# A change to a kernel

A Trainium2 kernel in Tile. Each change is traced through the code before it is run; then its result is given, and at the end why.

## The inputs

From the reference program:

~~~python
kernel_name = 'mk_recurrent_d1_jaxref_r4_cfdb0b'
_drawn_inputs = setup_inputs
def setup_inputs(seed: int=0):
    np.random.seed(seed)
    _w = jnp.asarray
    def _L0_attn_setup():
        import jax, jax.numpy as jnp
        import numpy as np
        B, T, D, H = (4, 512, 256, 16)
        HD = D // H
        def l2_norm(x, eps=1e-12):
            return x / jnp.maximum(jnp.linalg.norm(x, axis=-1, keepdims=True), eps)
        key = jax.random.key(seed)
        ks = jax.random.split(key, 11)
        std = 0.02
        w = lambda k, shape: jax.random.normal(k, shape, jnp.float32) * std
        return dict(x=jax.random.normal(ks[0], (B, T, D), jnp.float32), Wq=w(ks[1], (D, D)), Wk=w(ks[2], (D, D)), Wv=w(ks[3], (D, D)), Wgamma=w(ks[4], (D, H)), Wf1=w(ks[5], (D, HD)), Wf2=w(ks[6], (HD, D)), Wog1=w(ks[7], (D, HD)), Wog2=w(ks[8], (HD, D)), norm_w=jnp.ones((D,), jnp.float32), Wo=w(ks[9], (D, D)))
    _L0_attn_in = _L0_attn_setup()
    def _L0_ffn_setup():
        import jax, jax.numpy as jnp
        import numpy as np
        B, S, D = (2, 512, 256)
        E, K, DFF = (8, 2, 4 * 256)
        EPS_GATE = 1e-08
        EPS_LN = 1e-05
        key = jax.random.key(seed)
        ks = jax.random.split(key, 4)
        scaled = lambda k, shape, fan: jax.random.normal(k, shape, jnp.float32) / np.sqrt(fan).astype(np.float32)
        return {'x': jax.random.normal(ks[0], (B, S, D), jnp.float32), 'Wg': scaled(ks[1], (D, E), D), 'bg': jnp.zeros((E,), jnp.float32), 'W1': scaled(ks[2], (E, D, DFF), D), 'b1': jnp.zeros((E, DFF), jnp.float32), 'W2': scaled(ks[3], (E, DFF, D), DFF), 'b2': jnp.zeros((E, D), jnp.float32), 'gamma': jnp.ones((D,), jnp.float32), 'beta': jnp.zeros((D,), jnp.float32)}
    _L0_ffn_in = _L0_ffn_setup()
    _d = {'L0_attn_x': _L0_attn_in['x'], 'L0_attn_Wq': _L0_attn_in['Wq'], 'L0_attn_Wk': _L0_attn_in['Wk'], 'L0_attn_Wv': _L0_attn_in['Wv'], 'L0_attn_Wgamma': _L0_attn_in['Wgamma'], 'L0_attn_Wf1': _L0_attn_in['Wf1'], 'L0_attn_Wf2': _L0_attn_in['Wf2'], 'L0_attn_Wog1': _L0_attn_in['Wog1'], 'L0_attn_Wog2': _L0_attn_in['Wog2'], 'L0_attn_norm_w': _L0_attn_in['norm_w'], 'L0_attn_Wo': _L0_attn_in['Wo'], 'L0_ffn_Wg': _L0_ffn_in['Wg'], 'L0_ffn_bg': _L0_ffn_in['bg'], 'L0_ffn_W1': _L0_ffn_in['W1'], 'L0_ffn_b1': _L0_ffn_in['b1'], 'L0_ffn_W2': _L0_ffn_in['W2'], 'L0_ffn_b2': _L0_ffn_in['b2'], 'L0_ffn_gamma': _L0_ffn_in['gamma'], 'L0_ffn_beta': _L0_ffn_in['beta']}
    _x0 = _d['L0_attn_x']
    _d['L0_attn_x'] = jax.random.normal(jax.random.fold_in(jax.random.key(seed), 1), (8, 512, 256), dtype=_x0.dtype)
    del _x0
    return _d
def setup_inputs(seed=0):
    import zlib
    import numpy as np
    out = dict(_drawn_inputs(seed))
    spreads = {'L0_attn_norm_w': (1.0, 0.2),
     'L0_ffn_bg': (0.0, 0.1),
     'L0_ffn_b1': (0.0, 0.365),
     'L0_ffn_b2': (0.0, 0.1),
     'L0_ffn_gamma': (1.0, 0.2),
     'L0_ffn_beta': (0.0, 0.404)}
    factors = {'L0_attn_Wgamma': 8.0,
     'L0_attn_Wf1': 8.0,
     'L0_attn_Wf2': 8.0,
     'L0_attn_Wog1': 8.0,
     'L0_attn_Wog2': 8.0}
    for name, (base, spread) in spreads.items():
        noise = np.random.default_rng([zlib.crc32(name.encode()), seed]).standard_normal(out[name].shape)
        drawn = base * np.exp(spread * noise) if base else spread * noise
        out[name] = jnp.asarray(drawn.astype(out[name].dtype))
    for name, factor in factors.items():
        out[name] = (out[name] * factor).astype(out[name].dtype)
    return out
~~~

## The kernel

This version passes the check below. Parts that the changes do not touch are left out, as marked.

~~~python
from contextlib import ExitStack
from itertools import zip_longest
import concourse.bass as bass
import concourse.tile as tile
from concourse import mybir
from concourse.masks import make_identity
from concourse._compat import with_exitstack
F32 = mybir.dt.float32
I32 = mybir.dt.int32
AF = mybir.ActivationFunctionType
ALU = mybir.AluOpType
AX = mybir.AxisListType
PSUM = bass.MemoryType.PSUM
DRAM = bass.MemoryType.DRAM
P = 128
NB = 64
# ... lines 17 to 22 stand in the diff
def recurrent_attn_moe_kernel(
    ctx: ExitStack,
    tc: tile.TileContext,
    x: bass.AP,
    Wq: bass.AP,
    Wk: bass.AP,
    Wv: bass.AP,
    Wgamma: bass.AP,
    Wf1: bass.AP,
# ... lines 32 to 45 left out
):
    nc = tc.nc
    B, T, D = x.shape
    H = Wgamma.shape[1]
    HD = D // H
    E, _, DFF = W1.shape
    KD = D // P
    NF = DFF // P
    NTB = T // NB
    NP = B * NB // P
    NT = NTB * NP
    HP = P // HD
    SB = HB * HD
    NSB = P // SB
    NX = 2 * NT * P // TS + E - 1
    assert B * H == P and KD == 2 and 2 * NB == P and B * NB == 512 and NP == 4
    assert len(CS) == NTB and NSB <= 4 and 2 * SB <= P
    const = ctx.enter_context(tc.tile_pool(name="const", bufs=1))
    dram = ctx.enter_context(tc.tile_pool(name="dram", bufs=1, space=DRAM))
    ps_c = ctx.enter_context(tc.tile_pool(name="ps_c", bufs=1, space=PSUM))
    ps_p = ctx.enter_context(tc.tile_pool(name="ps_p", bufs=4, space=PSUM))
    def bank(name):
        return ps_p.tile([P, 512], F32, tag="ps", name=name)
    ident = const.tile([P, P], F32, name="ident")
# ... lines 70 to 72 left out
    ones = const.tile([P, P], F32, name="ones")
    nc.gpsimd.memset(ones, 1.0)
    upper = const.tile([P, P], F32, name="upper")
    nc.gpsimd.affine_select(
        upper, ones, pattern=[[1, P]], base=0, channel_multiplier=-1,
# ... lines 78 to 86 left out
    xs_dram = dram.tile([NX * TS, D], F32, name="xs_dram")
    y_dram = dram.tile([NX * TS, D], F32, name="y_dram")
    kqd_d, g_d, og_d, v_d, fq_d, pc_d, kt_d, ro_d, o_d = ([] for _ in range(9))
    for s, C in enumerate(CS):
        for to, shape, name in (
            (kqd_d, [3, P, HD, NB], "kqd"),
            (g_d, [P, NB], "g"),
            (og_d, [HD, B * NB], "og"),
            (v_d, [B // 2, NB, 2, D], "v"),
# ... lines 96 to 109 stand in the diff
    gam_sb = const.tile([P, D], F32, name="gam_sb")
    bet_sb = const.tile([P, D], F32, name="bet_sb")
    bg_sb = const.tile([P, E], F32, name="bg_sb")
    sp = ctx.enter_context(tc.tile_pool(name="inner", bufs=2))
    PC = ps_c.tile([P, 4, 4, P], F32, name="PC")
    nc.vector.memset(PC, 0.0)
    def rows_of(ap, s, bb):
        return ap.rearrange("(c bb) t d -> bb t c d", bb=2)[bb, s * NB : (s + 1) * NB]
    prologue = ctx.enter_context(ExitStack())
    tokens = prologue.enter_context(tc.tile_pool(name="tokens", bufs=1, side="right"))
    xn = tokens.tile([P, NT, D], F32, name="xn")
    b1T = tokens.tile([P, E * NF], F32, name="b1T")
    projecting = ExitStack()
    setup = projecting.enter_context(tc.tile_pool(name="setup", bufs=2, side="right"))
    def load_weight(name, w, n):
        t = setup.tile([P, KD, n], F32, name=name, bufs=1)
# ... lines 126 to 133 stand in the diff
        xt = xn[:, s * NP : (s + 1) * NP]
        mv = setup.tile([P, NP, 2], F32, name="mv")
        for n in range(NP):
            st = setup.tile([P, 6], F32, name="st", bufs=4)
            nc.vector.bn_stats(st, xt[:, n])
            nc.vector.bn_aggr(mv[:, n], st)
        rstd = setup.tile([P, NP], F32, name="rstd")
        nc.scalar.activation(rstd, mv[:, :, 1], AF.Sqrt, bias=eps)
        nc.vector.reciprocal(rstd, rstd)
        for n in range(NP):
            nc.vector.tensor_scalar(
                xt[:, n], xt[:, n], mv[:, n, 0:1], rstd[:, n : n + 1],
                ALU.subtract, ALU.mult,
# ... lines 147 to 153 stand in the diff
        )
    wf2_sb = setup.tile([HD, D], F32, name="wf2_sb", bufs=1)
# ... lines 156 to 166 stand in the diff
    zero = const.tile([P, D], F32, name="zero")
    nc.gpsimd.memset(zero, 0.0)
    pg = bank("pg")
    def transposed(s):
        xT = setup.tile([P, KD, B * NB], F32, name="xT")
        for j in range(KD):
            pt = bank("pt")
            for n in range(NP):
                nc.tensor.transpose(
                    pt[:, n * P : (n + 1) * P], xn[:, s * NP + n, j * P : (j + 1) * P], ident
                )
            nc.scalar.copy(xT[:, j], pt)
        return xT
    def logits(s, xT):
        for n in range(NP):
            for j in range(KD):
                nc.tensor.matmul(
                    pg[:, (s * NP + n) * E : (s * NP + n + 1) * E],
                    xT[:, j, n * P : (n + 1) * P],
                    wg_sb[:, j],
                    start=(j == 0),
                    stop=(j == KD - 1),
                )
    def project(s, xT):
# ... lines 191 to 229 left out
        for n in range(0, NP, 2):
            pv = bank("pv")
            for k in range(2):
                for j in range(KD):
                    nc.tensor.matmul(
# ... lines 235 to 238 left out
                        stop=(j == KD - 1),
# ... lines 240 to 242 left out
            for bb in range(2):
                nc.scalar.dma_start(
                    v_d[s][n : n + 2, :, bb].rearrange("c t d -> t c d"),
                    st[bb * NB : (bb + 1) * NB].rearrange("p (c d) -> p c d", c=2),
                )
# ... lines 248 to 261 stand in the diff
        step = 1
        while step < NT:
            t = gp.tile(shape, F32, tag="sums", name="sums", bufs=2)
            nc.vector.tensor_copy(t[:, :step], sums[-1][:, :step])
            nc.vector.tensor_tensor(
                t[:, step:], sums[-1][:, step:], sums[-1][:, : NT - step], ALU.add
            )
            sums.append(t)
            step *= 2
        upto = sums[-1]
        before = gp.tile(shape, F32, name="before")
        nc.vector.tensor_tensor(before, upto, both, ALU.subtract)
        pr = ps_p.tile([P, 512], F32, tag="ps", name="pr")
# ... lines 275 to 296 left out
        base = gp.tile([P, E], F32, name="base")
# ... lines 298 to 306 left out
        for i, hot in enumerate((hot1, hot2)):
            at = gp.tile(shape, F32, tag="sums", name="at", bufs=2)
# ... lines 309 to 324 left out
        NFREE = free.shape[1]
        nth = gp.tile([P, NFREE], I32, name="nth")
        nc.gpsimd.iota(nth, [[P, NFREE]], base=0, channel_multiplier=1)
        nthf = gp.tile([P, NFREE], F32, name="nthf")
        nc.vector.tensor_copy(nthf, nth)
        shape = [P, NFREE, E]
# ... lines 331 to 345 left out
        nc.gpsimd.iota(first, [[TS, NX]], base=0, channel_multiplier=0)
        firstf = gp.tile([P, NX], F32, name="firstf")
        nc.vector.tensor_copy(firstf, first)
        tiles = [P, NX, E]
        past = gp.tile(tiles, F32, name="past")
        nc.vector.tensor_tensor(
            past,
            firstf.unsqueeze(2).to_broadcast(tiles),
            end.unsqueeze(1).to_broadcast(tiles),
            ALU.is_ge,
        )
        which = gp.tile([P, NX], F32, name="which")
# ... lines 358 to 363 stand in the diff
        nc.vector.tensor_copy(numberf, number)
        nc.vector.tensor_tensor(
            past,
            which.unsqueeze(2).to_broadcast(tiles),
            numberf.unsqueeze(1).to_broadcast(tiles),
            ALU.is_equal,
        )
        pick = [P, NX, NF, E]
# ... lines 372 to 379 left out
    def gate(gp, pg):
        if True:
            shape = [P, NT, E]
            def wide(t):
# ... lines 384 to 431 left out
        for to, what in moves:
# ... lines 433 to 440 left out
    def op(size):
        return 0.08 + size / 960
    def fetch(s):
        raw = sp.tile([P, 3, HD, NB], F32, tag="raw", name="raw", bufs=1)
        nc.sync.dma_start(
            raw.rearrange("p n k t -> p n (k t)"), kqd_d[s].rearrange("n p k t -> p n (k t)")
        )
        g = sp.tile([P, NB], F32, name="g")
        nc.sync.dma_start(g, g_d[s])
        made[s] = raw, g
    def turn_keys(s):
        raw, g = made[s]
        X = sp.tile([P, 3, NB, HD], F32, name="X", bufs=1)
        for m in (0, 2, 1):
            nc.scalar.copy(X[:, m], raw[:, m].rearrange("p k t -> p t k"))
        sq = scratch([NB, HD], "scratch_q", NB * HD)
        nc.scalar.activation(sq, X[:, 0], AF.Square)
        made[s] = X, g, sq
    def scratch(shape, tag, room):
        t = sp.tile([P, room], F32, tag=tag, name=tag, bufs=1)
        size = 1
        for m in shape:
            size *= m
        axes = "abcd"[: len(shape)]
        return t[:, :size].rearrange(
            f"p ({' '.join(axes)}) -> p {' '.join(axes)}", **dict(zip(axes, shape))
        )
    def paired(one, other):
        for a, b in zip_longest(one, other, fillvalue=None):
            cost = 0.0
            for f in (a, b):
                if f is not None:
                    f()
                    cost += f.cost
            yield cost
    class Do:
        def __init__(self, cost, f, *args):
            self.cost, self.f, self.args = cost, f, args
        def __call__(self):
            self.f(*self.args)
    def fine(s):
        C = CS[s]
        n = NB // C
        W = C + HD
# ... lines 485 to 495 left out
        Z = sp.tile([P, n, C, W], F32, name="Z", bufs=3)
# ... lines 497 to 502 left out
        fq = sp.tile([P, HD, n, 2, C], F32, tag="raw", name="fq", bufs=1)
        A = sp.tile([P, n, C, C], F32, name="A", bufs=1)
        FA = sp.tile([P, 2 * B, n, 2 * C], F32, name="FA")
        PcF = sp.tile([P, 2 * B, n], F32, name="PcF")
        pcs = sp.tile([P, HD, n], F32, name="pcs")
        step = X.rearrange("p n (c i) k -> p n i c k", i=C)
        def product(m, i, upto, tag):
            pr = scratch([n, upto, HD], tag, NB * HD)
# ... lines 511 to 518 left out
        def reduce_one():
            if sums:
                to, pr = sums.pop(0)
                nc.vector.tensor_reduce(to, pr, AX.X, ALU.add)
        for i in range(C):
            if i:
                nc.vector.tensor_tensor(
# ... lines 526 to 528 left out
                    ALU.mult,
                )
                reduce_one()
                nc.vector.tensor_tensor(dec[:, :, i], dec[:, :, i - 1], dc[:, :, i], ALU.mult)
                pr = product(0, i, i, "scratch_a")
                reduce_one()
                sums.append((A[:, :, i, :i], pr))
            pr = product(1, i, i + 1, "scratch_q")
# ... lines 537 to 543 stand in the diff
            nc.vector.tensor_tensor(
                aq, X[:, m], dec.rearrange("p c i k -> p (c i) k"), ALU.mult
            )
            reduce_one()
            nc.scalar.copy(
                fq[:, :, :, m].rearrange("p k c i -> p c i k"),
# ... lines 550 to 569 stand in the diff
            nc.vector.tensor_tensor(
                pr,
                Z[:, :, l, l:].unsqueeze(2).to_broadcast([P, n, l, w]),
                A[:, :, l, :l].unsqueeze(3).to_broadcast([P, n, l, w]),
                ALU.mult,
# ... lines 575 to 588 stand in the diff
            yield Do(cost, product, l, w)
            yield Do(cost, add, l)
    def fine_cost(s):
        C = CS[s]
        n = NB // C
        return (
            8 * op(NB * HD)
            + C * op(n * HD)
# ... lines 597 to 632 stand in the diff
    def by_state(s, c):
        C = CS[s]
        FA, PcF = made[s][:2]
        S = now["S"]
        for m in range(4):
            for q in range(4):
                for b in range(NSB):
                    lo = b * SB
# ... lines 641 to 657 left out
    def store_chunks():
        for store in pending:
            store()
        pending.clear()
    def last(s, c):
        return s == NTB - 1 and c == NB // CS[s] - 1
    def add_v(s, c):
        C = CS[s]
        if c % 2 == 0:
            now["RO"] = cp[0].tile([P, 2, 2 * D], F32, name="RO")
        RO = now["RO"]
        ro = RO[:, c % 2]
        shape = "p (m b v) -> p m b v"
# ... lines 671 to 698 stand in the diff
                    )
    def renew():
        S = cp[0].tile([P, 4, 4, SB], F32, name="S")
        for h in range(HB):
            at = slice(h * HD, (h + 1) * HD)
            nc.vector.scalar_tensor_tensor(
                S.rearrange(flat)[:, :, at],
                p4.rearrange(flat)[:, :, at],
# ... lines 707 to 711 left out
        now["S"] = S
    def parts(s):
        n = NB // CS[s]
        if s < NTB - 2:
            return [(0, n)]
        if s == NTB - 2:
            return [(0, n // 2), (n // 2, n)]
        return [(0, n // 2), (n // 2, n * 3 // 4), (n * 3 // 4, n)]
# ... lines 720 to 765 stand in the diff
            w1 = mp.tile([P, KD, DFF], F32, name="w1")
# ... lines 767 to 775 stand in the diff
                xs, xs_dram[t * TS : (t + 1) * TS].rearrange("(n p) d -> p n d", p=P)
            )
            return xs
        def turn(xs):
            pt = bank("pt").rearrange("p (j t) -> p j t", j=KD)
            for j in range(KD):
                for n in range(TS // P):
                    nc.tensor.transpose(
                        pt[:, j, n * P : (n + 1) * P], xs[:, n, j * P : (j + 1) * P], ident
                    )
            xT = mp.tile([P, KD, TS], F32, name="xT_s")
# ... lines 787 to 797 stand in the diff
            hs = []
            for f in range(0, NF, 2):
                ph = bank("ph").rearrange("p (k t) -> p k t", k=2)
                h = mp.tile([P, 2, TS], F32, name="h", bufs=6)
                hs.append(h)
                for k in range(2):
                    for j in range(KD):
                        nc.tensor.matmul(
                            ph[:, k],
                            w1[:, j, (f + k) * P : (f + k + 1) * P],
                            xT[:, j],
                            start=(j == 0),
                            stop=(j == KD - 1),
                        )
                for k in range(2):
                    nc.scalar.activation(
# ... lines 814 to 821 stand in the diff
            if t + 1 < NX:
                xT = turn(xs)
# ... lines 824 to 830 stand in the diff
                        hs[f // 2][:, f % 2, n * P : (n + 1) * P],
                        w2[:, f],
                        start=False,
                        stop=(f == NF - 1),
# ... lines 835 to 859 stand in the diff
        nc.vector.bn_aggr(mv[:, i], st)
    def deviation(fp, mv):
        r = fp.tile([P, 2, NP], F32, name="r", bufs=4)
        nc.scalar.activation(r[:, 0], mv[:, :, 1], AF.Sqrt, bias=eps)
        yield 0.5
        nc.vector.reciprocal(r[:, 0], r[:, 0])
        nc.vector.scalar_tensor_tensor(r[:, 1], mv[:, :, 0], -1.0, r[:, 0], ALU.mult, ALU.mult)
        return r
    def normed(t, i, r):
# ... lines 869 to 900 stand in the diff
            for k in range(2):
                nc.tensor.matmul(
                    p2[:, k], og1[:, (i + k) * P : (i + k + 1) * P], wog2_sb, start=True, stop=True
                )
            sg = fp.tile([P, 2, D], F32, tag="half", name="sg", bufs=3)
# ... lines 906 to 926 stand in the diff
                nc.vector.tensor_tensor(o[:, i : i + 2], o[:, i : i + 2], sgs[i // 2], ALU.mult)
# ... lines 928 to 937 stand in the diff
            for k in range(2):
                for j in range(KD):
                    nc.tensor.transpose(pz[:, k, j], o[:, i + k, j * P : (j + 1) * P], ident)
            zT = fp.tile([P, 2, KD, P], F32, tag="half", name="zT", bufs=3)
            nc.scalar.copy(zT, pz)
            zTs.append(zT)
        yield 2.0
        for i in range(0, NP, 2):
            po = bank("po").rearrange("p (n d) -> p n d", n=2)
            for k in range(2):
                for j in range(KD):
                    nc.tensor.matmul(
                        po[:, k], zTs[i // 2][:, k, j], wo_sb[:, j],
                        start=(j == 0), stop=(j == KD - 1),
                    )
            nc.vector.tensor_tensor(g[:, i : i + 2], po, g[:, i : i + 2], ALU.mult)
# ... lines 954 to 964 stand in the diff
    nw_sb = setup.tile([P, KD], F32, name="nw_sb", bufs=1)
    for j in range(KD):
        nc.sync.dma_start(nw_sb[:, j : j + 1], norm_w[j * P : (j + 1) * P].unsqueeze(1))
    for j in range(KD):
        nc.vector.tensor_scalar_mul(wo_sb[:, j], wo_sb[:, j], nw_sb[:, j : j + 1])
    WAIT = "nothing to do yet"
    class Work:
        def __init__(self, lanes):
            self.lanes = lanes
            self.queue = []
            self.credit = 0.0
            self.turn = 0
        def spend(self, share):
            self.credit += share
            waiting = 0
            while self.queue and self.credit > 0 and waiting < self.lanes:
                self.turn = (self.turn + 1) % min(self.lanes, len(self.queue))
                cost = next(self.queue[self.turn], None)
                if cost is None:
                    self.queue.pop(self.turn)
                elif cost is WAIT:
                    waiting += 1
                else:
                    self.credit -= cost
                    waiting = 0
            if not self.queue or waiting:
                self.credit = 0.0
    def both(share, other):
        for _ in range(8):
            inner.spend(share / 8)
            beside.spend(other / 8)
    late = ExitStack()
    def everything_else():
        for s in range(1, NTB):
            xT = transposed(s)
            yield 1.0
            yield from project(s, xT)
        projecting.close()
        prologue.close()
        with tc.tile_pool(name="moe", bufs=2, side="right") as mp:
            yield from experts(mp)
# ... lines 1006 to 1062 stand in the diff
                if not last(s, c):
# ... lines 1064 to 1089 stand in the diff
    late.close()
_INS = [
    'L0_attn_x', 'L0_attn_Wq', 'L0_attn_Wk', 'L0_attn_Wv', 'L0_attn_Wgamma', 'L0_attn_Wf1',
    'L0_attn_Wf2', 'L0_attn_Wog1', 'L0_attn_Wog2', 'L0_attn_norm_w', 'L0_attn_Wo', 'L0_ffn_Wg',
# ... lines 1094 to 1096 left out
def kernel(**inputs):
# ... lines 1098 to 1104 left out
    for name in _INS:
        a = _np.ascontiguousarray(inputs[name])
        arrays[f"in_{name}_dram"] = a
        args.append(nc.dram_tensor(f"in_{name}_dram", a.shape, _mybir.dt.from_np(a.dtype), kind="ExternalInput").ap())
    for i, (shape, dtype) in enumerate(_OUTS):
        dt = _mybir.dt.from_np(_np.dtype(dtype))
        args.append(nc.dram_tensor(f"out_{i}_dram", shape, dt, kind="ExternalOutput").ap())
# ... lines 1112 to 1116 left out
~~~

## The check

Each version is built for the chip and then run in the instruction-level simulator with its race detector on. The run must end, and the outputs must be finite and agree with the reference within bounds. A version can fail by a data race, a semaphore race, a deadlock, NaN or inf, wrong values, a read of memory that it has not written, or a refusal by the build. The simulator fills memory that was never written with NaN and refuses most reads of bytes that still belong to an earlier tile. Tile gives a tile its slot at its first write; tiles of one tag take their slots in the order in which the code first writes them, while other ready work may be reordered; a deadlock over slots is found when the kernel is built.

## Change 1, to the kernel above

~~~diff
--- before.py
+++ after.py
@@ -17,6 +17,7 @@
 CS = [16, 16, 16, 16, 16, 16, 16, 16]
 HB = 4
 EARLY = 50.0
+LEAD = 10.0
 PART = 0.85
 TS = 256
 @with_exitstack
@@ -96,14 +97,16 @@
             (fq_d, [P, HD, 2 * NB], "fq"),
             (pc_d, [P, HD, NB // C], "pc"),
             (kt_d, [NB, P, HD], "kt"),
-            (ro_d, [B // 2, NB // C, 2 * C, 2 * D], "ro"),
-            (o_d, [P, NB, HD], "o"),
+            (ro_d, [B // 2, 2 * C, NB // C, 2 * D], "ro"),
+            (o_d, [NB, B, D], "o"),
         ):
             to.append(dram.tile(shape, F32, name=f"{name}_{s}"))
     share = const.tile([P, 2, NT], F32, name="share")
     slot = const.tile([P, 2, NT], I32, name="slot")
     free = const.tile([P, NX * TS // P - 2 * NT], I32, name="free")
     owner = const.tile([P, NX], I32, name="owner")
+    owned = const.tile([P, NX], F32, name="owned")
+    b2_sb = const.tile([E, D], F32, name="b2_sb")
     bias = const.tile([P, NX, NF], F32, name="bias")
     wo_sb = const.tile([P, KD, D], F32, name="wo_sb")
     wog2_sb = const.tile([HD, D], F32, name="wog2_sb")
@@ -126,8 +129,8 @@
         nc.sync.dma_start(t, w.rearrange("(j p) n -> p j n", p=P))
         return t
     def load_tokens(s):
-        for bb in range(2):
-            nc.sync.dma_start(
+        for bb, queue in enumerate((nc.sync, nc.scalar)):
+            queue.dma_start(
                 xn[bb * NB : (bb + 1) * NB, s * NP : (s + 1) * NP], rows_of(x, s, bb)
             )
     def norm(s):
@@ -147,7 +150,9 @@
             )
     wfg_sb = setup.tile([P, KD, 64 + HD], F32, name="wfg_sb", bufs=1)
     nc.gpsimd.memset(wfg_sb, 0.0)
-    load_tokens(0)
+    wg_sb = load_weight("wg_sb", Wg, E)
+    for s in range(NTB):
+        load_tokens(s)
     for lo, w in ((0, Wf1), (32, Wgamma), (64, Wog1)):
         nc.sync.dma_start(
             wfg_sb[:, :, lo : lo + HD], w.rearrange("(j p) n -> p j n", p=P)
@@ -156,11 +161,7 @@
     nc.sync.dma_start(wf2_sb, Wf2)
     wk_sb = load_weight("wk_sb", Wk, D)
     wq_sb = load_weight("wq_sb", Wq, D)
-    wg_sb = load_weight("wg_sb", Wg, E)
-    load_tokens(1)
     wv_sb = load_weight("wv_sb", Wv, D)
-    for s in range(2, NTB):
-        load_tokens(s)
     nc.sync.dma_start(bg_sb, bg.partition_broadcast(P))
     b1r = setup.tile([E * NF, P], F32, name="b1r", bufs=1)
     nc.sync.dma_start(b1r, b1.rearrange("e (f p) -> (e f) p", p=P))
@@ -248,14 +249,12 @@
             yield 1.8
     for s in range(NTB):
         norm(s)
-        xT = transposed(s)
-        logits(s, xT)
-        if s == 0:
-            for _ in project(s, xT):
-                pass
-            pb = bank("pb")
-            nc.tensor.transpose(pb[:, : E * NF], b1r, ident[: E * NF, : E * NF])
-            nc.vector.tensor_copy(b1T, pb[:, : E * NF])
+        logits(s, transposed(s))
+    for _ in project(0, transposed(0)):
+        pass
+    pb = bank("pb")
+    nc.tensor.transpose(pb[:, : E * NF], b1r, ident[: E * NF, : E * NF])
+    nc.vector.tensor_copy(b1T, pb[:, : E * NF])
     def route(gp, wide, hot1, hot2, both):
         shape = [P, NT, E]
         sums = [both]
@@ -358,6 +357,11 @@
         nc.vector.tensor_reduce(which, past, AX.X, ALU.add)
         nc.vector.tensor_scalar_min(which, which, float(E - 1))
         nc.vector.tensor_copy(owner, which)
+        lane = gp.tile([P, 1], I32, name="lane")
+        nc.gpsimd.iota(lane, [[1, 1]], base=0, channel_multiplier=1)
+        lanef = gp.tile([P, 1], F32, name="lanef")
+        nc.vector.tensor_copy(lanef, lane)
+        nc.vector.tensor_scalar(owned, which, lanef, None, ALU.is_equal)
         number = gp.tile([P, E], I32, name="number")
         nc.gpsimd.iota(number, [[1, E]], base=0, channel_multiplier=0)
         numberf = gp.tile([P, E], F32, name="numberf")
@@ -537,7 +541,6 @@
             sums.append((Z[:, :, : i + 1, i], pr))
             yield op(n * HD) + 5 * op(n * (i + 1) * HD)
         nc.vector.tensor_copy(pcs.rearrange("p k c -> p c k"), dec[:, :, C - 1])
-        nc.sync.dma_start(pc_d[s], pcs)
         reduce_one()
         for m, tag in ((0, "scratch_a"), (1, "scratch_o")):
             aq = scratch([NB, HD], tag, NB * HD)
@@ -550,20 +553,29 @@
                 aq.rearrange("p (c i) k -> p c i k", i=C),
             )
             yield 1.5 * op(NB * HD)
-        nc.sync.dma_start(fq_d[s], fq.rearrange("p k c a i -> p k (c a i)"))
-        nc.sync.dma_start(
-            FA.rearrange("p g c i -> p g (c i)"),
-            fq_d[s].rearrange("(g h) k x -> (h k) g x", h=HP),
-        )
-        nc.sync.dma_start(PcF, pc_d[s].rearrange("(g h) k c -> (h k) g c", h=HP))
-        if s + 1 < NTB:
-            fetch(s + 1)
-        made[s] = FA, PcF, Z, A
+        made[s] = FA, PcF, Z, A, fq, pcs
+    def hand_over(s, l):
+        C = CS[s]
+        if l == C - 2:
+            _, _, _, _, fq, pcs = made[s]
+            nc.sync.dma_start(fq_d[s], fq.rearrange("p k c a i -> p k (c a i)"))
+            nc.sync.dma_start(pc_d[s], pcs)
+        if l == C * 3 // 4:
+            FA, PcF = made[s][:2]
+            nc.sync.dma_start(
+                FA.rearrange("p g c i -> p g (c i)"),
+                fq_d[s].rearrange("(g h) k x -> (h k) g x", h=HP),
+            )
+            nc.sync.dma_start(PcF, pc_d[s].rearrange("(g h) k c -> (h k) g c", h=HP))
+            if s + 1 < NTB:
+                fetch(s + 1)
+        if l == C * 3 // 8 and s + 1 < NTB:
+            turn_keys(s + 1)
     def solve(s, lo, hi, tag):
         C = CS[s]
         n = hi - lo
         W = C + HD
-        Z, A = (t[:, lo:hi] for t in made[s][2:])
+        Z, A = (t[:, lo:hi] for t in made[s][2:4])
         kept = {}
         def product(l, w):
             pr = kept[l] = scratch([n, l, w], tag, NB * HD)
@@ -575,14 +587,14 @@
             )
         def add(l):
             nc.vector.tensor_tensor(Z[:, :, :l, l:], Z[:, :, :l, l:], kept.pop(l), ALU.add)
-            if l == C // 2 and lo == 0 and s + 1 < NTB:
-                turn_keys(s + 1)
+            if lo == 0:
+                hand_over(s, l)
             if l == 1 and hi == NB // C:
                 nc.sync.dma_start(
                     kt_d[s].rearrange("t p k -> p t k"),
                     made[s][2].rearrange("p c j w -> p (c j) w")[:, :, C:],
                 )
-                load_chunks(s, 0)
+                solved.append(s)
         for l in range(C - 1, 0, -1):
             w = W - l
             cost = op(n * l * w)
@@ -597,36 +609,41 @@
             + sum(5 * op(n * (i + 1) * HD) for i in range(C))
             + sum(2 * op(n * l * (C + HD - l)) for l in range(1, C))
         )
-    made = {}
+    made, solved = {}, []
     GC = 2
     vz, cp, pending = [], [], []
     now = {}
+    groups = [(s, c) for s, C in enumerate(CS) for c in range(0, NB // C, GC)]
     def open_chain(pool):
         cp.append(pool)
-        now["loads"] = 0
         for i in range(2):
             t = pool.tile([P, GC, 2 * D], F32, name=f"vz{i}", bufs=1)
-            nc.gpsimd.memset(t, 0.0)
+            nc.vector.memset(t, 0.0)
             vz.append(t)
+        for s, c in groups[:2]:
+            load_values(s, c)
     def begin_chain():
         S = cp[0].tile([P, 4, 4, SB], F32, name="S")
         nc.vector.memset(S, 0.0)
         now["S"] = S
-    def load_chunks(s, c):
+    def load_values(s, c):
         C = CS[s]
-        VZ = vz[now["loads"] % 2]
-        now["loads"] += 1
-        KT = cp[0].tile([P, GC, 2 * D], F32, name="KT")
+        VZ = vz[groups.index((s, c)) % 2]
         for q in range(4):
-            lo, at = 32 * q, slice(c * C, (c + GC) * C)
             nc.sync.dma_start(
-                VZ[lo : lo + C], v_d[s][q, at].rearrange("(c i) b d -> i c (b d)", i=C)
-            )
+                VZ[32 * q : 32 * q + C],
+                v_d[s][q, c * C : (c + GC) * C].rearrange("(c i) b d -> i c (b d)", i=C),
+            )
+        now["values", s, c] = VZ
+    def load_keys(s, c):
+        C = CS[s]
+        KT = cp[0].tile([P, 2 * D], F32, name="KT", bufs=3)
+        for q in range(4):
             nc.sync.dma_start(
-                KT[lo : lo + C],
-                kt_d[s][at, 32 * q : 32 * q + 32].rearrange("(c i) p k -> i c (p k)", i=C),
-            )
-        now[s, c // GC] = VZ, KT
+                KT[32 * q : 32 * q + C],
+                kt_d[s][c * C : (c + 1) * C, 32 * q : 32 * q + 32].rearrange("i p k -> i (p k)"),
+            )
+        now["keys", s, c] = KT
     p1 = PC[:, :NSB, :, P // 2 : P // 2 + SB]
     p4 = PC[:, :, :, :SB]
     flat = "p q m v -> p (q m) v"
@@ -671,28 +688,36 @@
         nc.vector.tensor_tensor(
             ro.rearrange(shape, m=4, v=SB),
             p1.rearrange("p b m v -> p m b v"),
-            now[s, c // GC][0][:, c % GC].rearrange(shape, m=4, v=SB),
+            now["values", s, c // GC * GC][:, c % GC].rearrange(shape, m=4, v=SB),
             ALU.add,
         )
         now["ro"] = ro
         def store():
+            if 2 * C == 32:
+                nc.gpsimd.dma_start(
+                    ro_d[s].rearrange("q r c d -> (q r) c d")[:, c - 1 : c + 1], RO
+                )
+                return
             for q in range(4):
-                nc.sync.dma_start(
-                    ro_d[s][q, c - 1 : c + 1].rearrange("c r d -> r c d"),
-                    RO[32 * q : 32 * q + 2 * C],
+                nc.gpsimd.dma_start(
+                    ro_d[s][q, :, c - 1 : c + 1], RO[32 * q : 32 * q + 2 * C]
                 )
         if c % 2 == 1:
             pending.append(store)
+        if c % GC == GC - 1:
+            at = groups.index((s, c - GC + 1)) + 2
+            if at < len(groups):
+                load_values(*groups[at])
     def by_keys(s, c):
         C = CS[s]
-        KT, ro = now[s, c // GC][1], now["ro"]
+        KT, ro = now["keys", s, c], now["ro"]
         for m in range(4):
             for q in range(4):
                 for b in range(NSB):
                     lo = m * P + b * SB
                     nc.tensor.matmul(
                         p4[b * SB : (b + 1) * SB, q, m],
-                        KT[32 * q : 32 * q + C, c % GC, lo : lo + SB],
+                        KT[32 * q : 32 * q + C, lo : lo + SB],
                         ro[32 * q : 32 * q + C, lo : lo + SB],
                         start=True,
                         stop=True,
@@ -720,46 +745,57 @@
     def load_output(s, lo, hi):
         C = CS[s]
         if lo == 0:
-            now["out", s] = cp[0].tile([P, NB // C, 2 * C, HD], F32, name="ro")
-        ro = now["out", s][:, lo:hi]
+            now["R", s] = cp[0].tile([P, C, NB // C, HD], F32, name="R")
+        R = now["R", s]
         for q in range(4):
-            nc.sync.dma_start(
-                ro[32 * q : 32 * q + 32].rearrange("p c r v -> p (c r) v"),
-                ro_d[s][q, lo:hi].rearrange("c r (p v) -> p (c r) v", v=HD),
-            )
+            src = ro_d[s][q, :C].rearrange("r c (p v) -> p r c v", v=HD)
+            dst = R[32 * q : 32 * q + 32]
+            if hi - lo == NB // C:
+                src, dst = (t.rearrange("p r c v -> p (r c) v") for t in (src, dst))
+                nc.sync.dma_start(dst, src)
+                continue
+            for c in range(lo, hi):
+                nc.sync.dma_start(dst[:, :, c], src[:, :, c])
+        loaded.append((s, lo))
     def output(s, lo, hi, tag):
         C = CS[s]
         n = hi - lo
         Z = made[s][2][:, lo:hi]
-        ro = now["out", s][:, lo:hi]
+        R = now["R", s][:, :, lo:hi]
+        if lo == 0:
+            now["O", s] = cp[0].tile([P, NB // C, C, HD], F32, name="O")
+        O = now["O", s][:, lo:hi]
         kept = {}
         def product(j):
             shape = [P, n, C - j, HD]
-            pr = kept[j] = scratch([n, C - j, HD], tag, NB * HD)
+            pr = kept[j] = scratch([n, C - j, HD], tag, NB * HD) if j else O
             nc.vector.tensor_tensor(
                 pr,
                 Z[:, :, j, j:C].unsqueeze(3).to_broadcast(shape),
-                ro[:, :, j].unsqueeze(2).to_broadcast(shape),
+                R[:, j].unsqueeze(2).to_broadcast(shape),
                 ALU.mult,
             )
         def add(j):
-            o = ro[:, :, C + j :]
+            o = O[:, :, j:]
             nc.vector.tensor_tensor(o, o, kept.pop(j), ALU.add)
-            if j == C - 1:
-                nc.sync.dma_start(
-                    o_d[s].rearrange("p (c i) v -> p c (i v)", i=C)[:, lo:hi],
-                    ro[:, :, C:].rearrange("p c i v -> p c (i v)"),
-                )
-                if hi == NB // C:
-                    written.append(s)
+        def store():
+            at = slice(lo * C, hi * C)
+            nc.sync.dma_start(
+                o_d[s][at].rearrange("t b (h v) -> (b h) t v", v=HD),
+                O.rearrange("p c i v -> p (c i) v"),
+            )
+            if hi == NB // C:
+                written.append(s)
         for j in range(C):
             cost = op(n * (C - j) * HD)
             yield Do(cost, product, j)
-            yield Do(cost, add, j)
+            if j:
+                yield Do(cost, add, j)
+        yield Do(0.0, store)
     def output_cost(s):
         C = CS[s]
-        return sum(2 * op(NB // C * i * HD) for i in range(1, C + 1))
-    written = []
+        return sum(2 * op(NB // C * i * HD) for i in range(1, C)) + op(NB * HD)
+    written, loaded, done = [], [], []
     def experts(mp):
         def load_weights(t):
             e = nc.sync.value_load(owner[0:1, t : t + 1], min_val=0, max_val=E - 1)
@@ -767,9 +803,7 @@
             nc.sync.dma_start(w1, W1[bass.ds(e, 1)].rearrange("o (j p) f -> p (o j) f", p=P))
             w2 = mp.tile([P, NF, D], F32, name="w2")
             nc.sync.dma_start(w2, W2[bass.ds(e, 1)].rearrange("o (f p) d -> p (o f) d", p=P))
-            b2e = mp.tile([1, D], F32, name="b2e")
-            nc.sync.dma_start(b2e, b2[bass.ds(e, 1)])
-            return w1, w2, b2e
+            return w1, w2
         def load_rows(t):
             xs = mp.tile([P, TS // P, D], F32, name="xs")
             nc.sync.dma_start(
@@ -787,11 +821,11 @@
             nc.scalar.copy(xT, pt)
             return xT
         def store(t, y):
-            nc.sync.dma_start(
+            nc.gpsimd.dma_start(
                 y_dram[t * TS : (t + 1) * TS].rearrange("(n p) d -> p n d", p=P), y
             )
-        xs, nxt, y = load_rows(0), load_rows(1), None
-        w1, w2, b2e = load_weights(0)
+        xs, nxt = load_rows(0), load_rows(1)
+        w1, w2 = load_weights(0)
         xT = turn(xs)
         yield 0.9
         for t in range(NX):
@@ -814,8 +848,6 @@
                         h[:, k], ph[:, k], AF.Gelu, bias=bias[:, t, f + k : f + k + 1]
                     )
                 if f == 0:
-                    if y is not None:
-                        store(t - 1, y)
                     xs, nxt = nxt, load_rows(t + 2) if t + 2 < NX else None
                     ahead = load_weights(t + 1) if t + 1 < NX else None
                 yield 1.9
@@ -824,7 +856,13 @@
                 yield 0.9
             py = bank("py").rearrange("p (n d) -> p n d", d=D)
             for n in range(TS // P):
-                nc.tensor.matmul(py[:, n], ones[0:1], b2e, start=True, stop=False)
+                nc.tensor.matmul(
+                    py[:, n],
+                    owned[:E, t : t + 1].to_broadcast([E, P]),
+                    b2_sb,
+                    start=True,
+                    stop=False,
+                )
                 for f in range(NF):
                     nc.tensor.matmul(
                         py[:, n],
@@ -835,25 +873,26 @@
                     )
                 if n == 0:
                     yield 3.9
-            y = mp.tile([P, TS // P, D], F32, name="y", bufs=1)
+            y = mp.tile([P, TS // P, D], F32, name="y")
             nc.scalar.copy(y, py)
+            store(t, y)
             if ahead:
-                w1, w2, b2e = ahead
+                w1, w2 = ahead
             yield 3.9
-        store(NX - 1, y)
     experts_cost = NX * (4 * 1.9 + 0.9 + 2 * 3.9)
     def gather(fp, s):
-        ys = fp.tile([P, NP, 2, D], F32, name="ys")
+        g = fp.tile([P, NP, D], F32, name="g", bufs=5)
+        y = fp.tile([P, NP, D], F32, name="y2")
         for i in range(NP):
             n = s * NP + i
-            for k in range(2):
-                ins = nc.gpsimd.indirect_dma_start(
-                    out=ys[:, i, k],
+            for k, to in enumerate((g, y)):
+                nc.gpsimd.indirect_dma_start(
+                    out=to[:, i],
                     out_offset=None,
                     in_=y_dram[:, :],
                     in_offset=bass.IndirectOffsetOnAxis(ap=slot[:, k, n : n + 1], axis=0),
                 )
-        return ys
+        return g, y
     def moments(fp, t, i, mv):
         st = fp.tile([P, 6], F32, name="st_f", bufs=4)
         nc.vector.bn_stats(st, t)
@@ -869,32 +908,43 @@
         nc.scalar.activation(
             t, t, AF.Identity, bias=r[:, 1, i : i + 1], scale=r[:, 0, i : i + 1]
         )
-    def finish(fp, s, ahead):
-        xt = fp.tile([P, NP, D], F32, name="xt_f")
-        for bb in range(2):
-            nc.sync.dma_start(xt[bb * NB : (bb + 1) * NB], rows_of(x, s, bb))
-        og1 = fp.tile([HD, B * NB], F32, name="og1")
-        nc.sync.dma_start(og1, og_d[s])
-        ys = ahead.pop(s)
-        yield 0.5
-        g = fp.tile([P, NP, D], F32, name="g")
-        mv = fp.tile([P, NP, 2], F32, name="mv_g")
+    def combine(fp, s, ahead, gates):
+        while s not in ahead:
+            yield WAIT
+        g, y = ahead.pop(s)
+        mv = fp.tile([P, NP, 2], F32, name="mv_g", bufs=3)
         for i in range(NP):
             n = s * NP + i
-            nc.scalar.activation(g[:, i], ys[:, i, 0], AF.Identity, scale=share[:, 0, n : n + 1])
+            nc.scalar.activation(g[:, i], g[:, i], AF.Identity, scale=share[:, 0, n : n + 1])
         yield 1.0
         for i in range(NP):
             n = s * NP + i
             nc.vector.scalar_tensor_tensor(
-                g[:, i], ys[:, i, 1], share[:, 1, n : n + 1], g[:, i], ALU.mult, ALU.add
-            )
-            moments(fp, g[:, i], i, mv)
-            yield 1.1
+                g[:, i], y[:, i], share[:, 1, n : n + 1], g[:, i], ALU.mult, ALU.add
+            )
+        yield 1.9
+        while s - 3 >= len(done):
+            yield WAIT
         if s + 2 < NTB:
             ahead[s + 2] = gather(fp, s + 2)
+        for i in range(NP):
+            moments(fp, g[:, i], i, mv)
+        yield 2.5
         r = yield from deviation(fp, mv)
         for i in range(NP):
             normed(g[:, i], i, r)
+        yield 1.0
+        wide = [P, NP, D]
+        nc.vector.tensor_tensor(g, g, gam_sb.unsqueeze(1).to_broadcast(wide), ALU.mult)
+        yield 1.2
+        nc.vector.tensor_tensor(g, g, bet_sb.unsqueeze(1).to_broadcast(wide), ALU.add)
+        nc.scalar.activation(g, g, AF.Silu)
+        gates[s] = g
+        yield 1.2
+    def finish(fp, s, gates):
+        og1 = fp.tile([HD, B * NB], F32, name="og1", bufs=1)
+        nc.sync.dma_start(og1, og_d[s])
+        yield 0.5
         sgs = []
         for i in range(0, NP, 2):
             p2 = bank("p2").rearrange("p (n d) -> p n d", n=2)
@@ -906,21 +956,20 @@
             nc.scalar.activation(sg, p2, AF.Sigmoid)
             sgs.append(sg)
         yield 1.5
-        wide = [P, NP, D]
-        nc.vector.tensor_tensor(g, g, gam_sb.unsqueeze(1).to_broadcast(wide), ALU.mult)
-        nc.vector.tensor_tensor(g, g, bet_sb.unsqueeze(1).to_broadcast(wide), ALU.add)
-        nc.scalar.activation(g, g, AF.Silu)
-        yield 2.5
         while s not in written:
             yield WAIT
-        o = fp.tile([P, NP, H, HD], F32, name="o_f")
-        for b in range(B):
-            lo = (b % 2) * NB
-            nc.sync.dma_start(
-                o[lo : lo + NB, b // 2], o_d[s][b * H : (b + 1) * H].rearrange("h t v -> t h v")
-            )
-        o = o.rearrange("p n h v -> p n (h v)")
+        o = fp.tile([P, NP, D], F32, name="o_f")
+        t = fp.tile([P, NP, D], F32, name="by_state", bufs=1)
+        for bb in range(2):
+            at = slice(bb * NB, (bb + 1) * NB)
+            for q in range(4):
+                nc.sync.dma_start(
+                    t[at, q],
+                    ro_d[s][q, CS[s] :, :, bb * D : (bb + 1) * D].rearrange("i c d -> c i d"),
+                )
+            nc.sync.dma_start(o[at], o_d[s].rearrange("t (c bb) d -> bb t c d", bb=2)[bb])
         yield 2.0
+        nc.vector.tensor_tensor(o, o, t, ALU.add)
         mv = fp.tile([P, NP, 2], F32, name="mv_f")
         for i in range(NP):
             if i % 2 == 0:
@@ -928,10 +977,16 @@
             moments(fp, o[:, i], i, mv)
             if i % 2:
                 yield 1.9
+        xt = fp.tile([P, NP, D], F32, name="xt_f")
+        for bb in range(2):
+            nc.sync.dma_start(xt[bb * NB : (bb + 1) * NB], rows_of(x, s, bb))
         r = yield from deviation(fp, mv)
         for i in range(NP):
             normed(o[:, i], i, r)
         yield 1.5
+        while s not in gates:
+            yield WAIT
+        g = gates[s]
         zTs = []
         for i in range(0, NP, 2):
             pz = bank("pz").rearrange("p (n j t) -> p n j t", n=2, j=KD)
@@ -954,11 +1009,13 @@
         yield 2.0
         nc.vector.tensor_tensor(xt, xt, g, ALU.add)
         for bb in range(2):
-            nc.sync.dma_start(rows_of(out, s, bb), xt[bb * NB : (bb + 1) * NB])
+            nc.gpsimd.dma_start(rows_of(out, s, bb), xt[bb * NB : (bb + 1) * NB])
+        done.append(s)
     with tc.tile_pool(name="gate", bufs=1) as gp:
         gate(gp, pg)
     scatter()
     nc.sync.dma_start(wog2_sb, Wog2)
+    nc.sync.dma_start(b2_sb, b2)
     nc.sync.dma_start(gam_sb, gamma.partition_broadcast(P))
     nc.sync.dma_start(bet_sb, beta.partition_broadcast(P))
     nc.sync.dma_start(wo_sb, Wo.rearrange("(j p) n -> p j n", p=P))
@@ -1006,57 +1063,75 @@
         fp = late.enter_context(tc.tile_pool(name="fin", bufs=2, side="right"))
         ahead = {s: gather(fp, s) for s in range(2)}
         yield 1.0
+        gates = {}
+        beside.queue.append(combine(fp, 0, ahead, gates))
         for s in range(NTB):
-            beside.queue.append(finish(fp, s, ahead))
-    inner, beside = Work(1), Work(2)
+            if s + 1 < NTB:
+                beside.queue.append(combine(fp, s + 1, ahead, gates))
+            beside.queue.append(finish(fp, s, gates))
+    inner, beside = Work(1), Work(4)
     beside.queue.append(everything_else())
+    def with_output(s):
+        n = NB // CS[s]
+        if s < 2:
+            return paired(
+                solve(s, 0, n // 2, "scratch_a"), solve(s, n // 2, n, "scratch_o")
+            )
+        return paired(
+            solve(s, 0, n, "scratch_a"), output(s - 2, 0, NB // CS[s - 2], "scratch_o")
+        )
+    def recurrence():
+        for s in range(NTB):
+            yield from fine(s)
+            while s > 1 and (s - 2, 0) not in loaded:
+                yield WAIT
+            yield from with_output(s)
+        s, n = NTB - 2, NB // CS[NTB - 2]
+        while (s, 0) not in loaded:
+            yield WAIT
+        yield from paired(
+            output(s, 0, n // 2, "scratch_a"), output(s, n // 2, n, "scratch_o")
+        )
+        s, n = NTB - 1, NB // CS[NTB - 1]
+        while (s, 0) not in loaded:
+            yield WAIT
+        yield from paired(output(s, 0, n // 2, "scratch_a"), ())
+        while (s, n // 2) not in loaded:
+            yield WAIT
+        yield from paired(
+            output(s, n // 2, n * 3 // 4, "scratch_a"), output(s, n * 3 // 4, n, "scratch_o")
+        )
     with tc.manual_schedule():
         fetch(0)
         turn_keys(0)
-        n = NB // CS[0]
-        def halves(s):
-            n = NB // CS[s]
-            return paired(
-                solve(s, 0, n // 2, "scratch_a"), solve(s, n // 2, n, "scratch_o")
-            )
-        inner.queue += [fine(0), halves(0)]
+        inner.queue.append(recurrence())
         open_chain(ctx.enter_context(tc.tile_pool(name="chain", bufs=2)))
         cost = fine_cost(0)
         for _ in range(4):
             both(cost / 4, EARLY / 4)
-        while inner.queue:
+        while 0 not in solved:
             inner.spend(1.0)
         begin_chain()
+        inner.spend(LEAD)
+        for c in range(2):
+            load_keys(0, c)
         per_chunk = (7 * 15.3 + experts_cost - EARLY) / (PART * sum(NB // C for C in CS))
         for s, C in enumerate(CS):
             n = NB // C
-            cost = output_cost(s - 1) if s else 0.0
-            if s + 1 < NTB:
-                inner.queue.append(fine(s + 1))
-                cost += fine_cost(s + 1)
-                if s:
-                    inner.queue.append(
-                        paired(
-                            solve(s + 1, 0, NB // CS[s + 1], "scratch_a"),
-                            *(output(s - 1, lo, hi, "scratch_o") for lo, hi in parts(s - 1)),
-                        )
-                    )
-                else:
-                    inner.queue.append(halves(1))
-            else:
-                inner.queue.append(
-                    paired(
-                        *(
-                            output(s - 1, lo, hi, tag)
-                            for (lo, hi), tag in zip(parts(s - 1), ("scratch_a", "scratch_o"))
-                        )
-                    )
-                )
+            while s not in solved:
+                inner.spend(1.0)
+            cost = fine_cost(s + 1) if s + 1 < NTB else 0.0
+            if s:
+                cost += output_cost(s - 1)
             cost /= n
             for c in range(n):
+                if s and c == 0:
+                    load_keys(s, 0)
+                if c + 1 < n:
+                    load_keys(s, c + 1)
                 by_state(s, c)
-                if c % GC == 1 and c + GC - 1 < n:
-                    load_chunks(s, c + GC - 1)
+                if s == NTB - 1 and c == 0:
+                    load_output(s - 1, 0, NB // CS[s - 1])
                 inner.spend(0.3 * cost)
                 add_v(s, c)
                 both(0.25 * cost, 0.5 * per_chunk)
@@ -1064,26 +1139,14 @@
                     by_keys(s, c)
                     inner.spend(0.25 * cost)
                     renew()
-                if c == n - 1:
-                    store_chunks()
-                    for lo, hi in parts(s):
-                        if s < NTB - 1 or lo:
-                            load_output(s, lo, hi)
-                both(0.2 * cost, 0.5 * per_chunk)
-                if s == NTB - 1 and c == n // 2 - 1:
-                    store_chunks()
-                    load_output(s, *parts(s)[0])
-                    inner.queue.append(paired(output(s, *parts(s)[0], "scratch_q"), ()))
-            while inner.queue:
-                inner.spend(1.0)
-        inner.queue.append(
-            paired(
-                *(
-                    output(s, lo, hi, tag)
-                    for (lo, hi), tag in zip(parts(s)[1:], ("scratch_a", "scratch_o"))
-                )
-            )
-        )
+                both(0.1 * cost, 0.25 * per_chunk)
+                if c == 1 and s and s < NTB - 1:
+                    load_output(s - 1, 0, NB // CS[s - 1])
+                if s == NTB - 1 and c == n // 2:
+                    load_output(s, 0, n // 2)
+                both(0.1 * cost, 0.25 * per_chunk)
+        store_chunks()
+        load_output(NTB - 1, n // 2, n)
         while inner.queue or beside.queue:
             inner.spend(3.0)
             beside.spend(3.0)
~~~

### Trace

1. Hunks in order.
- `LEAD` added. `ro_d` becomes [4, 32, 4, 512] and `o_d` [64, 8, 256].
- New const tiles `owned` [128, NX] and `b2_sb` [8, 256].
- `load_tokens` uses two queues; loads reordered; `project(0, ...)` moves after all `logits`.
- `route` writes `owned` from `which` and a lane iota.
- `fine` loses its DMAs; new `hand_over(s, l)` issues them from `solve`'s `add`.
- `load_chunks` splits into `load_values` and `load_keys` (`KT` [128, 512], bufs=3). The `RO` store becomes one gpsimd DMA.
- `load_output` and `output` use new tiles `R` and `O`.
- `experts` takes the b2 seed from `owned` and `b2_sb`; `y` gets 2 slots.
- `finish` splits into `combine` and `finish`; `g` has 5 slots; a `by_state` tile is added.
- The schedule moves to `recurrence()`, `Work(4)` and new `load_keys` / `load_output` calls.

2. Constants. B=8, T=512, NTB=8, C=16, n=4, NP=4, NT=32, SB=64, NSB=2, NX = 2·32·128/256 + 7 = 39.

3. `hand_over`. `solve` runs `for l in range(C - 1, 0, -1)`, so l goes 15 to 1. At l=14 come the stores to `fq_d` and `pc_d`. At l=12 come the loads of `FA` and `PcF`, then `fetch(s + 1)`. At l=6 comes `turn_keys(s + 1)`. `fq` shares tag `"raw"` (bufs=1) with the next `raw`; its last reader is the l=14 store, traced before the fetch. `fetch` and `turn_keys` overwrite `made[s + 1]`, not `made[s]`, and `fine(s + 1)` starts after `solve(s)`. `scratch_q` is not a `solve` tag. The order holds.

4. `Z` and `FA` slots. `Z` has bufs=3. `output(s - 2)` is traced beside `solve(s)`, before `fine(s + 1)` writes a fourth `Z`. `FA` has 2 slots. `FA(s+2)` is written in `solve(s + 2)`, behind `(s, 0) not in loaded`. That load is traced at c=1 of block s+1, after every `by_state(s, c)`. No later-traced reader holds either slot.

5. `load_keys` in block 0. Before the loop, `for c in range(2): load_keys(0, c)` writes KT#1 (chunk 0) and KT#2 (chunk 1). At s=0, c=0, `if c + 1 < n: load_keys(s, c + 1)` writes KT#3 for chunk 1 again and replaces `now["keys", 0, 1]`. KT#2 has no reader, so it is free once written. At c=1, KT#4 needs one of three slots. KT#1's reader `by_keys(0, 0)` is already traced. The duplicate wastes a load and blocks nothing. At s≥1, c=0 two tiles are loaded; the previous two are read by `by_keys(s-1, 2)` and `(s-1, 3)`, both traced. `kt_d[s]` is written just before `solved.append(s)`, and `while s not in solved` guards the loads. For s<2 the kt store sits in the second half's `add(1)`, which `paired` traces after the first half's.

6. Values. `open_chain` loads groups (0,0) and (0,2) into `vz0` and `vz1`; `v_d[0]` was written by `project(0)`. `add_v(0, 1)` loads group 2 = (1,0) after the last read of `vz0`. Is `v_d[s+1]` traced by then? `beside` has 50 units before the chain and about (107+491−50)/27.2 ≈ 20 per chunk, 80 per block. The full cost of `project` lies in omitted lines. The passing code also fetched `kqd_d[s+1]` one block ahead under a similar pace. In the new code `fetch(s + 2)` comes during block s; by block 0 the credit is 50 plus. The V part alone costs 2×1.8. This closes only probably.

7. `ro_d` traffic. The store `(q r) c d` [:, c−1:c+1] has shape [128, 2, 512], the shape of `RO`, and partition 32q+r matches. `load_output(s - 1)` is traced at c=1 of block s, or at s=7, c=0 directly after `by_state`. The store of chunks 2–3 of block s−1 is in `pending` until `store_chunks()`. The passing diff shows explicit calls only at `c == n - 1` and in the last block. With `RO` at 2 slots and stores queued at c=1 and c=3, another call stands in omitted lines, probably 641–657 inside `by_state`. That line is not printed. If it is there, all three loads follow their stores: (6,0) after `by_state(7,0)`, (7,0..2) after `by_state(7,2)`, and the last after the explicit `store_chunks()`.

8. `R` and `O`. `src` is [32, 16, 4, 16]; r has stride 2048 and c stride 512, so `(r c)` merges. `R[:, j]` is [P, n, HD]. `product(0)` writes all of `O`, and `add(j)` accumulates rows j onward. The rows `C:` formerly seeded the sum; `finish` now adds them as `t`. Its source is [c, i, 256] for batch 2q+bb, giving token c·16+i on 64 partitions. `o` uses `(c bb)`, the same batch map. In `o_d`, b has stride 256 and h stride 16, so `(b h)` merges. The add precedes the gate multiply, as before. For block 7, `load_output(7, 2, 4)` covers both quarter outputs. `R(7)` takes `R(5)`'s slot; `output(5)` is traced with `solve(7)`, before block 7 starts.

9. `written` in the paired halves. Both generators have equal length, so the `hi == 4` store comes last. `ro_d[s]` is fully stored by then.

10. The b2 seed. `owned[p, t] = (which == p)` is one-hot over partitions 0–7. `lhsT.T @ b2_sb` gives `b2[owner]` on every row. K=8 on both operands, both start at partition 0. The stationary operand has free step 0; the Trainium skill does not say whether an fp32 weight load accepts that. `b2_sb` is loaded before `experts` is traced. The `is_equal` takes an fp32 pointer scalar `lanef`, a legal form.

11. `g` slots, bufs=5. `combine(s)` gathers g(s+2) only when `len(done) > s − 3`, so g(s−3) is finished. Live tiles are then s−2 to s+2, five in all. `y2` has 2 slots: y(s+2) is written after `combine(s)` reads y(s), while y(s+1) waits.

12. Lanes. The queue is c0, c1, f0, c2, f1, c3, and so on, four active. c2 needs `ahead[2]` from c0; c3 needs `done` ≥ 1 from f0, which is earlier in the queue. Every wait points backward, so tracing ends.

13. Two `finish` lanes together. `og1` (bufs=1) is read at the next resume; f0 and f1 alternate, so f1's load may be traced between f0's load and its matmuls. In that case the og1 load on `nc.sync` waits on later PE work that depends on nothing later in the sync queue, which is no cycle. Tag `"half"` has 3 slots and each `finish` holds two `sg` across `WAIT`. A fourth `sg` could wait on f0's multiply behind ScalarE work. The passing code ran two `finish` lanes with the same tag, but with different timing. `combine` now puts its `Sqrt`, `normed` and `Silu` on ScalarE in that window, and VectorE instructions depend on them. If f1's second `Sigmoid` is traced before f0's multiply, ScalarE blocks, `combine`'s `reciprocal` blocks VectorE, and f0's multiply never runs. f0 and f1 are both active once c0 ends. The experts finish at about 85% of the chain, near block 6, when `written` already holds blocks 0–3 or so. f0 then passes `WAIT` at once: its stage costs are 0.5, 1.5, 2.0, then the multiplies. f1 enters only after c0's seven yields. f0, entered at the start, has finished its multiplies after five resumes. Later `finish` lanes stall on `written` for blocks 5–7, and two of them can then hold `sg` together. That cycle depends on exact trace timing and on how `manual_schedule` orders work.

14. Weighing. No fault is certain on the printed lines. The risks are a slot deadlock on `"half"` or `by_state`, the step-0 stationary operand, SBUF space in `fin` (not summable), and the unprinted `store_chunks()`. The riskiest new access is `load_output` reading `ro_d`, closed for the last part by the explicit `store_chunks()`. The forecast is a pass, with deadlock the main alternative.

Verdict before the run: it passes the check (chance of passing: 62 in 100).

### Result

The version deadlocked.

~~~text
DeadlockException: Deadlock detected!
Tile zT_10315 (needed by I-10316, InstTensorCopy from kernel.py::997) is waiting for a slot of tag 'half' of pool 'fin' (bufs=3); all of that tag's slots are held by sg_10272, sg_10303, sg_10308.
Tile xt_f_10391 (needed by I-10392, InstDMACopy from kernel.py::982) is waiting for a slot of tag 'xt_f' (without tag= or offset=, a tile's tag is its name) of pool 'fin' (bufs=2); all of that tag's slots are held by xt_f_10199, xt_f_10379.
If the tiles on a line above must be live at the same time, raise bufs= for their tag or give some of them another tag.
  line 1175, in kernel: with _tile.TileContext(nc) as tc:
~~~

## Trying a fix

Step 13 feared a fourth `sg`; the message names `zT_10315` against `sg_10272`, `sg_10303` and `sg_10308`. `Work(4)` keeps four generators open, so once combines end three `finish` lanes can interleave. The pair 10303, 10308 likely belongs to one lane. `sg_10272` likely is another lane's second gate, whose multiply is traced after a yield. ScalarE then stops at the copy into `zT`, and VectorE likely stops behind it before that multiply. `xt_f_10391` needs a third `xt_f` while `xt_f_10199` and `xt_f_10379` live, although bufs=2. `og1` and `by_state`, with one slot each, carry the same slip. A repair can bound the open finishes. One gate at the head of `finish` covers all four tags without new SBUF, whereas raising every bufs= would need space that cannot be summed.

~~~diff
--- before.py
+++ after.py
@@ -943,4 +943,6 @@
         yield 1.2
     def finish(fp, s, gates):
+        while s > len(done):
+            yield WAIT
         og1 = fp.tile([HD, B * NB], F32, name="og1", bufs=1)
         nc.sync.dma_start(og1, og_d[s])
~~~

One `finish` is open at a time: two `sg` are read before two `zT` are written, and `og1`, `by_state` and `xt_f` each have one live tile, so three, one, one and two slots suffice. The gate waits only for earlier queue entries, and `combine` keeps its lanes, so tracing ends. `r` holds at most three combines and one finish in four slots. The step-0 stationary operand and the omitted call of `store_chunks` remain hidden risks. Chance of passing: 80 in 100.

The patched version passed the check.

The run confirms that limiting the open `finish` generators ends the deadlock; the patched version was not run on a chip. It does not show which lane held `sg_10272`, nor that `og1` or `by_state` alone would block. The gate cures the fault but orders more than needed: no two `finish` overlap, and waiting ones occupy lanes.

## Why change 1 failed

The deciding rule comes from the message: tiles of one tag that are live together cannot outnumber its slots. `sg` and `zT` share three slots, and a `finish` holds two of either kind across a yield.

The same tag stood in the passing kernel, where `Work(2)` allowed at most two open `finish` generators. That bound excluded a third lane, but two `sg` and two `zT` still make four, so the order of the two lanes also mattered.

On a chip. The build stops while the instructions are being ordered, so no program exists and nothing reaches a chip.

The trace in hindsight. Step 13 reached the tag but opened with "Two `finish` lanes together" and counted only `sg`. It never counted `zT`, although both have `tag="half"`. Step 12's queue shows three: once c0, c1 and c2 end, the lanes are f0, f1, c3 and f2, and `while s not in written` can bunch any three later. Three `xt` also exceed the two slots of `xt_f`, and three `o` exceed the two of `o_f`. The cycle through `combine`'s `reciprocal` is not what the message names. Step 14 left the tag as an open risk and still forecast a pass.

Step 6 miscounts: `experts_cost` is 39 × 16.3 = 635.7, not 491, so about 25 per chunk and 102 per block.

The step-0 stationary operand remains in the patched version, so it did not cause the deadlock. The single-slot `by_state` remains too, but one `finish` at a time now uses it, so the pass does not show that it was safe before.

To carry over. When a change raises the number of generators traced side by side, count how many instances of one function can be active, then add up per pool tag every tile name that they hold across a yield and compare the sum with `bufs`. A larger sum is not yet a deadlock: it becomes one where the use that would free a slot cannot run until the write that waits for the slot has run, for example because it stands behind that write in an engine's queue.
